# A change to a kernel

A Trainium2 kernel in Tile. Each change is traced through the code before it is run; then its result is given, and at the end why.

## The inputs

From the reference program:

~~~python
kernel_name = 'mk_prb_d1_jaxref_r4_38b7f1'
~~~

The reference program's inputs, by name, type and shape:

~~~text
L0_attn_x: float32 [2, 2048, 256]
L0_attn_time_decay: float32 [256]
L0_attn_time_first: float32 [256]
L0_attn_key_w: float32 [256, 256]
L0_attn_value_w: float32 [256, 256]
L0_attn_recep_w: float32 [256, 256]
L0_attn_out_w: float32 [256, 256]
L0_ffn_gate_w: float32 [8, 256]
L0_ffn_gate_b: float32 [8]
L0_ffn_w1: float32 [8, 256, 256]
L0_ffn_b1: float32 [8, 256]
L0_ffn_w3: float32 [8, 256, 256]
L0_ffn_b3: float32 [8, 256]
L0_ffn_w2: float32 [8, 256, 256]
L0_ffn_b2: float32 [8, 256]
L0_ffn_ws1: float32 [512, 256]
L0_ffn_bs1: float32 [512]
L0_ffn_ws3: float32 [512, 256]
L0_ffn_bs3: float32 [512]
L0_ffn_ws2: float32 [256, 512]
L0_ffn_bs2: float32 [256]
~~~

## The kernel

This version passes the check below.

~~~python
from contextlib import ExitStack
import concourse.bass as bass
import concourse.tile as tile
from concourse import mybir
from concourse.bass import ts
from concourse.masks import make_identity
from concourse._compat import with_exitstack
F32 = mybir.dt.float32
AF = mybir.ActivationFunctionType
ALU = mybir.AluOpType
AX = mybir.AxisListType
PSUM = bass.MemoryType.PSUM
P = 128
B, T, C = 2, 2048, 256
E = 8
I = 256
SI = 512
W = 512
NSTEP = T // W
NC = C // P
NT = W // P
NI = I // P
NSI = SI // P
EPS = 1e-5
V_B1, V_B3, V_BS1, V_BS3, V_TD, V_TF = 0, E * NI, 2 * E * NI, 2 * E * NI + NSI, 2 * E * NI + 2 * NSI, 2 * E * NI + 2 * NSI + NC
NV = V_TF + NC
@with_exitstack
def rwkv_moe_kernel(
    ctx: ExitStack,
    tc: tile.TileContext,
    x: bass.AP,
    vecs: bass.AP,
    w_gate: bass.AP,
    b_gate: bass.AP,
    w_attn: bass.AP,
    w_exp: bass.AP,
    b_out: bass.AP,
    w_sh13: bass.AP,
    w_sh2: bass.AP,
    out: bass.AP,
):
    nc = tc.nc
    const = ctx.enter_context(tc.tile_pool(name="const", bufs=1))
    two = ctx.enter_context(tc.tile_pool(name="two", bufs=2))
    four = ctx.enter_context(tc.tile_pool(name="four", bufs=4))
    one = ctx.enter_context(tc.tile_pool(name="one", bufs=1))
    ps_h = ctx.enter_context(tc.tile_pool(name="ps_h", bufs=4, space=PSUM))
    ps_o = ctx.enter_context(tc.tile_pool(name="ps_o", bufs=2, space=PSUM))
    ps_p = ctx.enter_context(tc.tile_pool(name="ps_p", bufs=2, space=PSUM))
    def fixed(shape, name):
        return const.tile(shape, F32, tag=name, name=name)
    def load_x(s):
        tiles = []
        for b in range(B):
            xt = four.tile([P, NT, C], F32, tag="x", name=f"x_{s}_{b}")
            nc.sync.dma_start(xt, x[b, ts(s, W), :].rearrange("(n p) c -> p n c", p=P))
            tiles.append(xt)
        return tiles
    xs = {0: load_x(0)}
    vec = fixed([P, NV], "vec")
    nc.sync.dma_start(vec, vecs)
    wg = fixed([P, NC, E], "wg")
    nc.sync.dma_start(wg, w_gate.rearrange("p (k e) -> p k e", k=NC))
    bg = fixed([P, E], "bg")
    nc.sync.dma_start(bg, b_gate.partition_broadcast(P))
    wa = {}
    for n, name in enumerate(("wv", "wr", "wo")):
        wa[name] = fixed([P, NC, C], name)
        nc.sync.dma_start(wa[name], w_attn[n].rearrange("p (k d) -> p k d", k=NC))
    we = []
    for e in range(E):
        t = fixed([P, 3, NC, C], f"we{e}")
        nc.sync.dma_start(t, w_exp[e].rearrange("p (m k d) -> p m k d", m=3, k=NC))
        we.append(t)
    ws13 = fixed([P, 2, NC, SI], "ws13")
    nc.sync.dma_start(ws13, w_sh13.rearrange("p (m k i) -> p m k i", m=2, k=NC))
    ws2 = fixed([P, NSI, C], "ws2")
    nc.sync.dma_start(ws2, w_sh2.rearrange("p (k d) -> p k d", k=NSI))
    bo = fixed([P, C], "bo")
    nc.gpsimd.memset(bo, 0.0)
    nc.sync.dma_start(bo[: E + 1, :], b_out)
    ident = fixed([P, P], "ident")
    make_identity(nc, ident)
    zero = fixed([P, 1], "zero")
    nc.gpsimd.memset(zero, 0.0)
    eps = fixed([P, 1], "eps")
    nc.gpsimd.memset(eps, EPS)
    rev = fixed([P, E], "rev")
    for e in range(E):
        nc.gpsimd.memset(rev[:, e : e + 1], float(E - e))
    pad = fixed([P, B * NT, P], "pad")
    nc.gpsimd.memset(pad, 0.0)
    nc.gpsimd.memset(pad[:, :, E : E + 1], 1.0)
    tdp = fixed([P, NC], "tdp")
    nc.vector.tensor_scalar(tdp, vec[:, V_TD : V_TD + NC], 0.0, None, ALU.max)
    st_pp = fixed([P, NC], "st_pp")
    nc.gpsimd.memset(st_pp, -10000.0)
    st_bb = fixed([P, NC], "st_bb")
    nc.gpsimd.memset(st_bb, 0.0)
    st_aa = fixed([P, B, NC], "st_aa")
    nc.gpsimd.memset(st_aa, 0.0)
    xnT, rw, gate, gateT = {}, {}, {}, {}
    def norm(s):
        stats = two.tile([P, B * NT, 6], F32, tag="stats", name=f"stats_{s}")
        mv = two.tile([P, B * NT, 2], F32, tag="mv", name=f"mv_{s}")
        for b in range(B):
            for n in range(NT):
                nc.vector.bn_stats(stats[:, b * NT + n, :], xs[s][b][:, n, :])
                nc.vector.bn_aggr(mv[:, b * NT + n, :], stats[:, b * NT + n, :])
        rstd = two.tile([P, B * NT], F32, tag="rstd", name=f"rstd_{s}")
        nc.scalar.activation(rstd, mv[:, :, 1], AF.Sqrt, bias=eps)
        nc.vector.reciprocal(rstd, rstd)
        for b in range(B):
            yield
            xT = four.tile([P, NC, W], F32, tag="xnT", name=f"xnT_{s}_{b}")
            xnT[s, b] = xT
            tp = [ps_p.tile([P, W], F32, tag="p", name=f"tp_{s}_{b}_{k}") for k in range(NC)]
            for n in range(NT):
                i = b * NT + n
                xn = four.tile([P, C], F32, tag="xn", name=f"xn_{s}_{i}")
                nc.vector.tensor_scalar(
                    xn, xs[s][b][:, n, :], mv[:, i, 0:1], rstd[:, i : i + 1], ALU.subtract, ALU.mult
                )
                for k in range(NC):
                    nc.tensor.transpose(tp[k][:, ts(n, P)], xn[:, ts(k, P)], ident)
            for k in range(NC):
                nc.scalar.copy(xT[:, k, :], tp[k])
    def router(s):
        G = B * NT
        lp = ps_p.tile([P, G, E], F32, tag="p", name=f"lp_{s}")
        for b in range(B):
            for n in range(NT):
                for k in range(NC):
                    nc.tensor.matmul(
                        lp[:, b * NT + n, :], xnT[s, b][:, k, ts(n, P)], wg[:, k, :],
                        start=(k == 0), stop=(k == NC - 1),
                    )
        def small(name, cols=E):
            return two.tile([P, G, cols] if cols > 1 else [P, G], F32, tag=name, name=f"{name}_{s}")
        def over_e(a):
            return a.unsqueeze(2).to_broadcast([P, G, E])
        revb = rev.unsqueeze(1).to_broadcast([P, G, E])
        sc, eq, first, second, rest = (small(n) for n in ("sc", "eq", "first", "second", "rest"))
        m, q = small("m", 1), small("q", 1)
        nc.vector.tensor_tensor(sc, lp, bg.unsqueeze(1).to_broadcast([P, G, E]), ALU.add)
        nc.vector.tensor_reduce(m, sc, AX.X, ALU.max)
        nc.vector.tensor_tensor(sc, sc, over_e(m), ALU.subtract)
        nc.scalar.activation(sc, sc, AF.Exp)
        nc.vector.tensor_reduce(q, sc, AX.X, ALU.add)
        nc.vector.reciprocal(q, q)
        nc.vector.tensor_tensor(sc, sc, over_e(q), ALU.mult)
        def best(of, which):
            nc.vector.tensor_reduce(m, of, AX.X, ALU.max)
            nc.vector.tensor_tensor(eq, of, over_e(m), ALU.is_equal)
            nc.vector.tensor_tensor(eq, eq, revb, ALU.mult)
            nc.vector.tensor_reduce(q, eq, AX.X, ALU.max)
            nc.vector.tensor_tensor(which, revb, over_e(q), ALU.is_equal)
        best(sc, first)
        nc.vector.scalar_tensor_tensor(rest, first, -2.0, sc, ALU.mult, ALU.add)
        best(rest, second)
        g = small("gate")
        nc.vector.tensor_tensor(first, first, second, ALU.add)
        nc.vector.tensor_tensor(g, first, sc, ALU.mult)
        gate[s] = g
        nc.vector.tensor_copy(pad[:, :, :E], g)
        yield
        for b in range(B):
            gp = ps_p.tile([P, W], F32, tag="p", name=f"gp_{s}_{b}")
            for n in range(NT):
                nc.tensor.transpose(gp[:, ts(n, P)], pad[:, b * NT + n, :], ident)
            gT = four.tile([P, W], F32, tag="gT", name=f"gT_{s}_{b}")
            nc.scalar.copy(gT, gp)
            gateT[s, b] = gT
    def decay(s, c):
        td, tf = vec[:, V_TD + c : V_TD + c + 1], vec[:, V_TF + c : V_TF + c + 1]
        def wide(name, pool=two, cols=W):
            return pool.tile([P, cols], F32, tag=name, name=f"{name}_{s}_{c}")
        pp = wide("pp", one, W + 1)
        nc.gpsimd.tensor_copy(pp[:, 0:1], st_pp[:, c : c + 1])
        nc.vector.tensor_tensor_scan(
            pp[:, 1:], tdp[:, c : c + 1].to_broadcast([P, W]), zero.to_broadcast([P, W]),
            pp[:, 0:1], ALU.add, ALU.add,
        )
        nc.gpsimd.tensor_copy(st_pp[:, c : c + 1], pp[:, W:])
        was, now = pp[:, :W], pp[:, 1:]
        e1, e2, e1b, e2b = wide("e1"), wide("e2"), wide("e1b"), wide("e2b")
        nc.gpsimd.tensor_tensor(e1b, was, now, ALU.subtract)
        nc.scalar.activation(e1b, e1b, AF.Exp)
        nc.vector.scalar_tensor_tensor(e2b, was, td, now, ALU.add, ALU.subtract)
        nc.scalar.activation(e2b, e2b, AF.Exp)
        d = wide("d", one)
        nc.vector.scalar_tensor_tensor(d, was, tf, was, ALU.add, ALU.subtract)
        nc.gpsimd.tensor_scalar(e1, d, 0.0, None, ALU.max)
        nc.scalar.activation(e1, e1, AF.Exp, scale=-1.0)
        nc.gpsimd.tensor_scalar(e2, d, 0.0, None, ALU.min)
        nc.scalar.activation(e2, e2, AF.Exp)
        bb = wide("bb", one, W + 1)
        nc.gpsimd.tensor_copy(bb[:, 0:1], st_bb[:, c : c + 1])
        nc.vector.tensor_tensor_scan(bb[:, 1:], e1b, e2b, bb[:, 0:1], ALU.mult, ALU.add)
        nc.gpsimd.tensor_copy(st_bb[:, c : c + 1], bb[:, W:])
        den = wide("den", one)
        nc.gpsimd.tensor_tensor(den, e1, bb[:, :W], ALU.mult)
        nc.vector.tensor_tensor(den, den, e2, ALU.add)
        nc.vector.tensor_scalar(den, den, 1e-6, None, ALU.add)
        nc.vector.reciprocal(den, den)
        nc.vector.scalar_tensor_tensor(e1, e1, 0.5, den, ALU.mult, ALU.mult)
        nc.vector.scalar_tensor_tensor(e2, e2, 0.5, den, ALU.mult, ALU.mult)
        return e1, e2, e1b, e2b
    def attention(s):
        for b in range(B):
            rw[s, b] = four.tile([P, NC, W], F32, tag="rw", name=f"rw_{s}_{b}")
        for c in range(NC):
            of_state, of_v, e1b, e2b = decay(s, c)
            for b in range(B):
                yield
                def wide(name, pool=two, cols=W):
                    return pool.tile([P, cols], F32, tag=name, name=f"{name}_{s}_{b}_{c}")
                vr = []
                for name in ("wv", "wr"):
                    pt = ps_p.tile([P, W], F32, tag="p", name=f"{name}p_{s}_{b}_{c}")
                    for k in range(NC):
                        nc.tensor.matmul(
                            pt, wa[name][:, k, ts(c, P)], xnT[s, b][:, k, :],
                            start=(k == 0), stop=(k == NC - 1),
                        )
                    vr.append(pt)
                v, r = vr
                u = wide("u", one)
                nc.vector.tensor_tensor(u, e2b, v, ALU.mult)
                wkv = wide("wkv")
                nc.vector.tensor_tensor(wkv, of_v, v, ALU.mult)
                th = wide("th")
                nc.scalar.activation(th, r, AF.Tanh, scale=0.5)
                aa = wide("aa", two, W + 1)
                state = st_aa[:, b, c : c + 1]
                nc.gpsimd.tensor_copy(aa[:, 0:1], state)
                nc.vector.tensor_tensor_scan(aa[:, 1:], e1b, u, aa[:, 0:1], ALU.mult, ALU.add)
                nc.gpsimd.tensor_copy(state, aa[:, W:])
                nc.gpsimd.tensor_tensor(aa[:, :W], aa[:, :W], of_state, ALU.mult)
                nc.gpsimd.tensor_tensor(wkv, wkv, aa[:, :W], ALU.add)
                nc.vector.scalar_tensor_tensor(rw[s, b][:, c, :], th, 1.0, wkv, ALU.add, ALU.mult)
    def prep(s):
        if s + 1 < NSTEP:
            xs[s + 1] = load_x(s + 1)
        yield from norm(s)
        yield
        yield from router(s)
        yield
        yield from attention(s)
    def hidden(s, b, w1, w3, n_inner, b1, b3, name):
        xT = xnT[s, b]
        hT = (two if n_inner == NI else one).tile([P, n_inner, W], F32, tag=f"h{n_inner}", name=f"h_{name}")
        for i in range(n_inner):
            p1 = ps_h.tile([P, W], F32, tag="h", name=f"p1_{name}_{i}")
            p3 = ps_h.tile([P, W], F32, tag="h", name=f"p3_{name}_{i}")
            for pt, w in ((p1, w1), (p3, w3)):
                for k in range(NC):
                    nc.tensor.matmul(
                        pt, w[:, k, ts(i, P)], xT[:, k, :], start=(k == 0), stop=(k == NC - 1)
                    )
            si = two.tile([P, W], F32, tag="si", name=f"si_{name}_{i}")
            nc.scalar.activation(si, p1, AF.Silu, bias=vec[:, b1 + i : b1 + i + 1])
            nc.vector.scalar_tensor_tensor(
                hT[:, i, :], p3, vec[:, b3 + i : b3 + i + 1], si, ALU.add, ALU.mult
            )
        return hT
    accs = {}
    def expert(s, b, e):
        hT = hidden(
            s, b, we[e][:, 0], we[e][:, 1], NI, V_B1 + e * NI, V_B3 + e * NI, f"{s}_{b}_{e}"
        )
        def output():
            if e == 0:
                accs[s, b] = two.tile([P, NT, C], F32, tag="acc", name=f"acc_{s}_{b}")
            acc = accs[s, b]
            for half in range(NT // 2):
                po = ps_o.tile([P, 2, C], F32, tag="o", name=f"po_{s}_{b}_{e}_{half}")
                for j in range(2):
                    n = 2 * half + j
                    for i in range(NI):
                        nc.tensor.matmul(
                            po[:, j, :], hT[:, i, ts(n, P)], we[e][:, 2, i, :],
                            start=(i == 0), stop=(i == NI - 1),
                        )
                for j in range(2):
                    n = 2 * half + j
                    nc.vector.scalar_tensor_tensor(
                        acc[:, n, :], po[:, j, :], gate[s][:, b * NT + n, e : e + 1],
                        xs[s][b][:, n, :] if e == 0 else acc[:, n, :], ALU.mult, ALU.add,
                    )
        return output
    def shared(s, b):
        hT = hidden(s, b, ws13[:, 0], ws13[:, 1], NSI, V_BS1, V_BS3, f"{s}_{b}_s")
        def output():
            acc = accs.pop((s, b))
            for half in range(NT // 2):
                po = ps_o.tile([P, 2, C], F32, tag="o", name=f"po_{s}_{b}_s_{half}")
                for j in range(2):
                    n = ts(2 * half + j, P)
                    terms = [(gateT[s, b][:, n], bo)]
                    terms += [(rw[s, b][:, c, n], wa["wo"][:, c, :]) for c in range(NC)]
                    terms += [(hT[:, i, n], ws2[:, i, :]) for i in range(NSI)]
                    for i, (l, r) in enumerate(terms):
                        nc.tensor.matmul(
                            po[:, j, :], l, r, start=(i == 0), stop=(i == len(terms) - 1)
                        )
                both = acc[:, 2 * half : 2 * half + 2, :]
                nc.vector.tensor_tensor(both, po, both, ALU.add)
            nc.sync.dma_start(out[b, ts(s, W), :].rearrange("(n p) c -> p n c", p=P), acc)
        return output
    pending = None
    for _ in prep(0):
        pass
    for s in range(NSTEP):
        ahead = prep(s + 1) if s + 1 < NSTEP else iter(())
        for b in range(B):
            for e in range(E + 1):
                then = expert(s, b, e) if e < E else shared(s, b)
                if pending is not None:
                    pending()
                pending = then
                next(ahead, None)
        for _ in ahead:
            pass
    pending()
def kernel(**inputs):
    import numpy as _np
    import concourse.bacc as _bacc
    import concourse.tile as _tile
    from concourse import mybir as _mybir
    from concourse.bass_utils import run_bass_kernel_spmd as _run
    a = {name: _np.asarray(v) for name, v in inputs.items()}
    attn = {n: a[f"L0_attn_{n}"] for n in ("x", "time_decay", "time_first", "value_w", "recep_w", "out_w")}
    ffn = {n[len("L0_ffn_") :]: v for n, v in a.items() if n.startswith("L0_ffn_")}
    def weights(w):
        o, i = w.shape
        return w.T.reshape(i // P, P, o).transpose(1, 0, 2).reshape(P, -1)
    def columns(v):
        return v.reshape(-1, P).T
    cat = _np.concatenate
    arrays = {
        "x": attn["x"],
        "vecs": cat(
            [columns(v) for v in (ffn["b1"], ffn["b3"], ffn["bs1"], ffn["bs3"], attn["time_decay"], attn["time_first"])],
            axis=1,
        ),
        "w_gate": weights(ffn["gate_w"]),
        "b_gate": ffn["gate_b"],
        "w_attn": _np.stack([weights(attn[n]) for n in ("value_w", "recep_w", "out_w")]),
        "w_exp": _np.stack(
            [cat([weights(ffn[n][e]) for n in ("w1", "w3", "w2")], axis=1) for e in range(E)]
        ),
        "b_out": cat([ffn["b2"], ffn["bs2"][None, :]], axis=0),
        "w_sh13": cat([weights(ffn["ws1"]), weights(ffn["ws3"])], axis=1),
        "w_sh2": weights(ffn["ws2"]),
    }
    nc = _bacc.Bacc("TRN2", target_bir_lowering=False, num_devices=1)
    fed, args = {}, []
    for name, v in arrays.items():
        v = _np.ascontiguousarray(v)
        fed[f"in_{name}_dram"] = v
        args.append(nc.dram_tensor(f"in_{name}_dram", v.shape, _mybir.dt.from_np(v.dtype), kind="ExternalInput").ap())
    args.append(nc.dram_tensor("out_0_dram", (B, T, C), F32, kind="ExternalOutput").ap())
    with _tile.TileContext(nc) as tc:
        rwkv_moe_kernel(tc, *args)
    r = _run(nc, [fed], core_ids=[0])
    return r.results[0]["out_0_dram"]
~~~

## The check

Each version is built for the chip and then run in the instruction-level simulator with its race detector on. The run must end, and the outputs must be finite and agree with the reference within bounds. A version can fail by a data race, a semaphore race, a deadlock, NaN or inf, wrong values, a read of memory that it has not written, or a refusal by the build. The simulator fills memory that was never written with NaN and refuses most reads of bytes that still belong to an earlier tile. Tile gives a tile its slot at its first write; tiles of one tag take their slots in the order in which the code first writes them, while other ready work may be reordered; a deadlock over slots is found when the kernel is built.

## Change 1, to the kernel above

~~~diff
--- before.py
+++ after.py
@@ -2,14 +2,19 @@
 import concourse.bass as bass
 import concourse.tile as tile
 from concourse import mybir
+from concourse.ap import dram_disjoint_views
 from concourse.bass import ts
 from concourse.masks import make_identity
 from concourse._compat import with_exitstack
 F32 = mybir.dt.float32
+I32 = mybir.dt.int32
+U32 = mybir.dt.uint32
 AF = mybir.ActivationFunctionType
 ALU = mybir.AluOpType
 AX = mybir.AxisListType
 PSUM = bass.MemoryType.PSUM
+DRAM = bass.MemoryType.DRAM
+ENG = mybir.EngineType
 P = 128
 B, T, C = 2, 2048, 256
 E = 8
@@ -22,6 +27,9 @@
 NI = I // P
 NSI = SI // P
 EPS = 1e-5
+NCH = B * NSTEP
+G = NCH * NT
+TILES = 2 * B * T // P + E - 1
 V_B1, V_B3, V_BS1, V_BS3, V_TD, V_TF = 0, E * NI, 2 * E * NI, 2 * E * NI + NSI, 2 * E * NI + 2 * NSI, 2 * E * NI + 2 * NSI + NC
 NV = V_TF + NC
 @with_exitstack
@@ -41,46 +49,69 @@
 ):
     nc = tc.nc
     const = ctx.enter_context(tc.tile_pool(name="const", bufs=1))
+    one = ctx.enter_context(tc.tile_pool(name="one", bufs=1))
     two = ctx.enter_context(tc.tile_pool(name="two", bufs=2))
     four = ctx.enter_context(tc.tile_pool(name="four", bufs=4))
-    one = ctx.enter_context(tc.tile_pool(name="one", bufs=1))
+    p_x = ctx.enter_context(tc.tile_pool(name="p_x", bufs=3))
+    p_rw = ctx.enter_context(tc.tile_pool(name="p_rw", bufs=6))
+    p_xT = ctx.enter_context(tc.tile_pool(name="p_xT", bufs=NCH))
+    p_u = ctx.enter_context(tc.tile_pool(name="p_u", bufs=12))
+    dram = ctx.enter_context(tc.tile_pool(name="dram", bufs=1, space=DRAM))
     ps_h = ctx.enter_context(tc.tile_pool(name="ps_h", bufs=4, space=PSUM))
     ps_o = ctx.enter_context(tc.tile_pool(name="ps_o", bufs=2, space=PSUM))
     ps_p = ctx.enter_context(tc.tile_pool(name="ps_p", bufs=2, space=PSUM))
-    def fixed(shape, name):
-        return const.tile(shape, F32, tag=name, name=name)
-    def load_x(s):
-        tiles = []
-        for b in range(B):
-            xt = four.tile([P, NT, C], F32, tag="x", name=f"x_{s}_{b}")
-            nc.sync.dma_start(xt, x[b, ts(s, W), :].rearrange("(n p) c -> p n c", p=P))
-            tiles.append(xt)
-        return tiles
-    xs = {0: load_x(0)}
+    def fixed(shape, name, dtype=F32):
+        return const.tile(shape, dtype, tag=name, name=name)
+    def u(shape, name, dtype=F32):
+        return p_u.tile(shape, dtype, tag="u", name=name)
+    def rows(t, c):
+        return t[c % B, ts(c // B, W), :].rearrange("(n p) c -> p n c", p=P)
+    def flat(t, c):
+        return t[ts(c, W), :].rearrange("(n p) c -> p n c", p=P)
+    def chunk(src, name):
+        t = p_x.tile([P, NT, C], F32, tag="x", name=name)
+        nc.sync.dma_start(t, src)
+        return t
+    xn_d = dram.tile([B * T, C], F32, tag="xn_d", name="xn_d")
+    part_d = dram.tile([B * T, C], F32, tag="part_d", name="part_d")
+    bias_d = dram.tile([2 * E * NI, P], F32, tag="bias_d", name="bias_d")
+    xs_d = dram.tile([TILES * P, C], F32, tag="xs_d", name="xs_d")
+    ys_d = dram.tile([TILES * P, C], F32, tag="ys_d", name="ys_d")
+    xs_views = dram_disjoint_views(xs_d, 2 * G)
     vec = fixed([P, NV], "vec")
     nc.sync.dma_start(vec, vecs)
+    first = {c: chunk(rows(x, c), f"x_{c}") for c in range(2)}
     wg = fixed([P, NC, E], "wg")
     nc.sync.dma_start(wg, w_gate.rearrange("p (k e) -> p k e", k=NC))
     bg = fixed([P, E], "bg")
     nc.sync.dma_start(bg, b_gate.partition_broadcast(P))
-    wa = {}
-    for n, name in enumerate(("wv", "wr", "wo")):
-        wa[name] = fixed([P, NC, C], name)
-        nc.sync.dma_start(wa[name], w_attn[n].rearrange("p (k d) -> p k d", k=NC))
-    we = []
-    for e in range(E):
-        t = fixed([P, 3, NC, C], f"we{e}")
-        nc.sync.dma_start(t, w_exp[e].rearrange("p (m k d) -> p m k d", m=3, k=NC))
-        we.append(t)
     ws13 = fixed([P, 2, NC, SI], "ws13")
     nc.sync.dma_start(ws13, w_sh13.rearrange("p (m k i) -> p m k i", m=2, k=NC))
+    wa = {}
+    def load_attn():
+        for n, name in enumerate(("wv", "wr", "wo")):
+            wa[name] = fixed([P, NC, C], name)
+            nc.sync.dma_start(wa[name], w_attn[n].rearrange("p (k d) -> p k d", k=NC))
     ws2 = fixed([P, NSI, C], "ws2")
-    nc.sync.dma_start(ws2, w_sh2.rearrange("p (k d) -> p k d", k=NSI))
-    bo = fixed([P, C], "bo")
-    nc.gpsimd.memset(bo, 0.0)
-    nc.sync.dma_start(bo[: E + 1, :], b_out)
+    we = fixed([P, E, 3, NC, C], "we")
+    b2 = fixed([P, E, C], "b2")
+    bs2 = fixed([P, C], "bs2")
+    b13 = fixed([P, E, 2, I], "b13")
+    def load_late():
+        nc.sync.dma_start(ws2, w_sh2.rearrange("p (k d) -> p k d", k=NSI))
+        nc.sync.dma_start(bs2, b_out[E, :].partition_broadcast(P))
+        for e in range(E):
+            nc.sync.dma_start(we[:, e], w_exp[e].rearrange("p (m k d) -> p m k d", m=3, k=NC))
+            nc.sync.dma_start(b2[:, e, :], b_out[e, :].partition_broadcast(P))
     ident = fixed([P, P], "ident")
     make_identity(nc, ident)
+    ones = fixed([P, P], "ones")
+    nc.gpsimd.memset(ones, 1.0)
+    before = fixed([P, P], "before")
+    nc.gpsimd.memset(before, 1.0)
+    nc.gpsimd.affine_select(
+        out=before, in_=before, pattern=[[1, P]], compare_op=ALU.is_gt, fill=0.0, base=0, channel_multiplier=-1
+    )
     zero = fixed([P, 1], "zero")
     nc.gpsimd.memset(zero, 0.0)
     eps = fixed([P, 1], "eps")
@@ -88,9 +119,8 @@
     rev = fixed([P, E], "rev")
     for e in range(E):
         nc.gpsimd.memset(rev[:, e : e + 1], float(E - e))
-    pad = fixed([P, B * NT, P], "pad")
-    nc.gpsimd.memset(pad, 0.0)
-    nc.gpsimd.memset(pad[:, :, E : E + 1], 1.0)
+    starts = fixed([P, TILES], "starts")
+    nc.gpsimd.iota(starts, pattern=[[P, TILES]], base=0, channel_multiplier=0, allow_small_or_imprecise_dtypes=True)
     tdp = fixed([P, NC], "tdp")
     nc.vector.tensor_scalar(tdp, vec[:, V_TD : V_TD + NC], 0.0, None, ALU.max)
     st_pp = fixed([P, NC], "st_pp")
@@ -99,49 +129,60 @@
     nc.gpsimd.memset(st_bb, 0.0)
     st_aa = fixed([P, B, NC], "st_aa")
     nc.gpsimd.memset(st_aa, 0.0)
-    xnT, rw, gate, gateT = {}, {}, {}, {}
-    def norm(s):
-        stats = two.tile([P, B * NT, 6], F32, tag="stats", name=f"stats_{s}")
-        mv = two.tile([P, B * NT, 2], F32, tag="mv", name=f"mv_{s}")
-        for b in range(B):
-            for n in range(NT):
-                nc.vector.bn_stats(stats[:, b * NT + n, :], xs[s][b][:, n, :])
-                nc.vector.bn_aggr(mv[:, b * NT + n, :], stats[:, b * NT + n, :])
-        rstd = two.tile([P, B * NT], F32, tag="rstd", name=f"rstd_{s}")
+    score = [fixed([P, G], f"score{w}") for w in range(2)]
+    slot = [fixed([P, G], f"slot{w}", I32) for w in range(2)]
+    owner = fixed([P, TILES], "owner", I32)
+    xnT, rw, hid, sums = {}, {}, {}, {}
+    lp = ps_o.tile([P, G, E], F32, tag="o", name="lp")
+    def norm(c):
+        xt = first.pop(c) if c in first else chunk(rows(x, c), f"x_{c}")
+        stats = two.tile([P, NT, 6], F32, tag="stats", name=f"stats_{c}")
+        mv = two.tile([P, NT, 2], F32, tag="mv", name=f"mv_{c}")
+        for n in range(NT):
+            nc.vector.bn_stats(stats[:, n, :], xt[:, n, :])
+            nc.vector.bn_aggr(mv[:, n, :], stats[:, n, :])
+        rstd = two.tile([P, NT], F32, tag="rstd", name=f"rstd_{c}")
         nc.scalar.activation(rstd, mv[:, :, 1], AF.Sqrt, bias=eps)
         nc.vector.reciprocal(rstd, rstd)
-        for b in range(B):
-            yield
-            xT = four.tile([P, NC, W], F32, tag="xnT", name=f"xnT_{s}_{b}")
-            xnT[s, b] = xT
-            tp = [ps_p.tile([P, W], F32, tag="p", name=f"tp_{s}_{b}_{k}") for k in range(NC)]
-            for n in range(NT):
-                i = b * NT + n
-                xn = four.tile([P, C], F32, tag="xn", name=f"xn_{s}_{i}")
-                nc.vector.tensor_scalar(
-                    xn, xs[s][b][:, n, :], mv[:, i, 0:1], rstd[:, i : i + 1], ALU.subtract, ALU.mult
+        xT = p_xT.tile([P, NC, W], F32, tag="xnT", name=f"xnT_{c}")
+        xnT[c] = xT
+        tp = [ps_p.tile([P, W], F32, tag="p", name=f"tp_{c}_{k}") for k in range(NC)]
+        for n in range(NT):
+            nc.vector.tensor_scalar(
+                xt[:, n, :], xt[:, n, :], mv[:, n, 0:1], rstd[:, n : n + 1], ALU.subtract, ALU.mult
+            )
+            for k in range(NC):
+                nc.tensor.transpose(tp[k][:, ts(n, P)], xt[:, n, ts(k, P)], ident)
+        nc.sync.dma_start(flat(xn_d, c), xt)
+        for k in range(NC):
+            nc.scalar.copy(xT[:, k, :], tp[k])
+        yield
+        for n in range(NT):
+            for k in range(NC):
+                nc.tensor.matmul(
+                    lp[:, c * NT + n, :], xT[:, k, ts(n, P)], wg[:, k, :], start=(k == 0), stop=(k == NC - 1)
                 )
-                for k in range(NC):
-                    nc.tensor.transpose(tp[k][:, ts(n, P)], xn[:, ts(k, P)], ident)
-            for k in range(NC):
-                nc.scalar.copy(xT[:, k, :], tp[k])
-    def router(s):
-        G = B * NT
-        lp = ps_p.tile([P, G, E], F32, tag="p", name=f"lp_{s}")
-        for b in range(B):
-            for n in range(NT):
-                for k in range(NC):
-                    nc.tensor.matmul(
-                        lp[:, b * NT + n, :], xnT[s, b][:, k, ts(n, P)], wg[:, k, :],
-                        start=(k == 0), stop=(k == NC - 1),
-                    )
-        def small(name, cols=E):
-            return two.tile([P, G, cols] if cols > 1 else [P, G], F32, tag=name, name=f"{name}_{s}")
+    def biases():
+        bp = ps_p.tile([2 * E * NI, P], F32, tag="p", name="bp")
+        nc.tensor.transpose(bp, vec[:, : 2 * E * NI], ident)
+        bt = one.tile([2 * E * NI, P], F32, tag="bt", name="bt")
+        nc.scalar.copy(bt, bp)
+        nc.sync.dma_start(bias_d, bt)
+        for m in range(2):
+            part = bias_d[ts(m, E * NI), :].rearrange("(e i) p -> e (i p)", e=E)
+            nc.sync.dma_start(b13[:, :, m, :], part.partition_broadcast(P))
+    def route():
+        def ge(name):
+            return u([P, G, E], name)
         def over_e(a):
             return a.unsqueeze(2).to_broadcast([P, G, E])
+        def small(name, shape=(P, E)):
+            return one.tile(list(shape), F32, tag=name, name=name)
         revb = rev.unsqueeze(1).to_broadcast([P, G, E])
-        sc, eq, first, second, rest = (small(n) for n in ("sc", "eq", "first", "second", "rest"))
-        m, q = small("m", 1), small("q", 1)
+        sc, eq, one1, one2 = (ge(n) for n in ("sc", "eq", "one1", "one2"))
+        both = u([P, E, G], "both")
+        rest = both.rearrange("p e g -> p (e g)").rearrange("p (g e) -> p g e", e=E)
+        m, q = small("m", (P, G)), small("q", (P, G))
         nc.vector.tensor_tensor(sc, lp, bg.unsqueeze(1).to_broadcast([P, G, E]), ALU.add)
         nc.vector.tensor_reduce(m, sc, AX.X, ALU.max)
         nc.vector.tensor_tensor(sc, sc, over_e(m), ALU.subtract)
@@ -149,33 +190,81 @@
         nc.vector.tensor_reduce(q, sc, AX.X, ALU.add)
         nc.vector.reciprocal(q, q)
         nc.vector.tensor_tensor(sc, sc, over_e(q), ALU.mult)
-        def best(of, which):
-            nc.vector.tensor_reduce(m, of, AX.X, ALU.max)
-            nc.vector.tensor_tensor(eq, of, over_e(m), ALU.is_equal)
+        yield
+        def best(of, which, top):
+            nc.vector.tensor_reduce(top, of, AX.X, ALU.max)
+            nc.vector.tensor_tensor(eq, of, over_e(top), ALU.is_equal)
             nc.vector.tensor_tensor(eq, eq, revb, ALU.mult)
             nc.vector.tensor_reduce(q, eq, AX.X, ALU.max)
             nc.vector.tensor_tensor(which, revb, over_e(q), ALU.is_equal)
-        best(sc, first)
-        nc.vector.scalar_tensor_tensor(rest, first, -2.0, sc, ALU.mult, ALU.add)
-        best(rest, second)
-        g = small("gate")
-        nc.vector.tensor_tensor(first, first, second, ALU.add)
-        nc.vector.tensor_tensor(g, first, sc, ALU.mult)
-        gate[s] = g
-        nc.vector.tensor_copy(pad[:, :, :E], g)
+        best(sc, one1, score[0])
+        nc.vector.scalar_tensor_tensor(rest, one1, -2.0, sc, ALU.mult, ALU.add)
+        best(rest, one2, score[1])
         yield
-        for b in range(B):
-            gp = ps_p.tile([P, W], F32, tag="p", name=f"gp_{s}_{b}")
-            for n in range(NT):
-                nc.tensor.transpose(gp[:, ts(n, P)], pad[:, b * NT + n, :], ident)
-            gT = four.tile([P, W], F32, tag="gT", name=f"gT_{s}_{b}")
-            nc.scalar.copy(gT, gp)
-            gateT[s, b] = gT
+        nc.vector.tensor_tensor(
+            both, one1.rearrange("p g e -> p e g"), one2.rearrange("p g e -> p e g"), ALU.add
+        )
+        run = u([P, E, G], "run")
+        nc.vector.tensor_tensor_scan(
+            run.rearrange("p e g -> p (e g)"), both.rearrange("p e g -> p (e g)"),
+            zero.to_broadcast([P, E * G]), 0.0, ALU.add, ALU.add,
+        )
+        last = small("last")
+        nc.vector.tensor_copy(last, run[:, :, G - 1])
+        cp = ps_p.tile([P, 2, E], F32, tag="p", name="cp")
+        nc.tensor.matmul(cp[:, 0, :], ones, last, start=True, stop=True)
+        nc.tensor.matmul(cp[:, 1, :], before, last, start=True, stop=True)
+        upto = small("upto", (P, 3, E))
+        nc.vector.tensor_copy(upto[:, :2, :], cp)
+        nc.vector.tensor_copy(upto[:, 2, :], last)
+        each = small("each", (P, 3, E))
+        nc.vector.tensor_copy(each[:, :, 0:1], upto[:, :, 0:1])
+        nc.vector.tensor_tensor(each[:, :, 1:], upto[:, :, 1:], upto[:, :, : E - 1], ALU.subtract)
+        room_i = one.tile([P, E], I32, tag="room_i", name="room_i")
+        nc.vector.tensor_scalar(room_i, each[:, 0, :], float(P - 1), None, ALU.add)
+        nc.vector.tensor_scalar(room_i, room_i, 7, 7, ALU.logical_shift_right, ALU.logical_shift_left)
+        room = small("room")
+        nc.vector.tensor_copy(room, room_i)
+        end = small("end")
+        nc.vector.tensor_tensor_scan(end, room, zero.to_broadcast([P, E]), 0.0, ALU.add, ALU.add)
+        off = small("off")
+        nc.vector.tensor_tensor(off, end, room, ALU.subtract)
+        nc.vector.tensor_tensor(off, off, each[:, 1, :], ALU.add)
+        nc.vector.tensor_tensor(off, off, upto[:, 2, :], ALU.subtract)
+        nc.vector.tensor_tensor(off, off, each[:, 2, :], ALU.add)
+        nc.vector.tensor_scalar(off, off, -1.0, None, ALU.add)
+        nc.vector.tensor_tensor(run, run, off.unsqueeze(2).to_broadcast([P, E, G]), ALU.add)
+        for which, to in zip((one1, one2), slot):
+            nc.vector.tensor_tensor(eq, which, run.rearrange("p e g -> p g e"), ALU.mult)
+            nc.vector.tensor_reduce(q, eq, AX.X, ALU.add)
+            nc.vector.tensor_copy(to, q)
+        yield
+        past = p_x.tile([P, TILES, E], F32, tag="x", name="past")
+        nc.vector.tensor_tensor(
+            past, end.unsqueeze(1).to_broadcast([P, TILES, E]),
+            starts.unsqueeze(2).to_broadcast([P, TILES, E]), ALU.is_le,
+        )
+        count = small("count", (P, TILES))
+        nc.vector.tensor_reduce(count, past, AX.X, ALU.add)
+        nc.vector.tensor_scalar(owner, count, float(E - 1), None, ALU.min)
+    def scatter(c):
+        xt = chunk(flat(xn_d, c), f"xr_{c}")
+        for n in range(NT):
+            g = c * NT + n
+            for w in range(2):
+                nc.gpsimd.indirect_dma_start(
+                    out=xs_views[2 * g + w],
+                    out_offset=bass.IndirectOffsetOnAxis(ap=slot[w][:, g : g + 1], axis=0),
+                    in_=xt[:, n, :],
+                    in_offset=None,
+                )
+            if n % 2:
+                yield
     def decay(s, c):
         td, tf = vec[:, V_TD + c : V_TD + c + 1], vec[:, V_TF + c : V_TF + c + 1]
-        def wide(name, pool=two, cols=W):
-            return pool.tile([P, cols], F32, tag=name, name=f"{name}_{s}_{c}")
-        pp = wide("pp", one, W + 1)
+        def wide(name, cols=W):
+            return one.tile([P, cols], F32, tag=name, name=f"{name}_{s}_{c}")
+        pp = wide("pp", W + 1)
         nc.gpsimd.tensor_copy(pp[:, 0:1], st_pp[:, c : c + 1])
         nc.vector.tensor_tensor_scan(
             pp[:, 1:], tdp[:, c : c + 1].to_broadcast([P, W]), zero.to_broadcast([P, W]),
@@ -188,17 +277,16 @@
         nc.scalar.activation(e1b, e1b, AF.Exp)
         nc.vector.scalar_tensor_tensor(e2b, was, td, now, ALU.add, ALU.subtract)
         nc.scalar.activation(e2b, e2b, AF.Exp)
-        d = wide("d", one)
-        nc.vector.scalar_tensor_tensor(d, was, tf, was, ALU.add, ALU.subtract)
-        nc.gpsimd.tensor_scalar(e1, d, 0.0, None, ALU.max)
+        nc.vector.scalar_tensor_tensor(e2, was, tf, was, ALU.add, ALU.subtract)
+        nc.gpsimd.tensor_scalar(e1, e2, 0.0, None, ALU.max)
         nc.scalar.activation(e1, e1, AF.Exp, scale=-1.0)
-        nc.gpsimd.tensor_scalar(e2, d, 0.0, None, ALU.min)
+        nc.gpsimd.tensor_scalar(e2, e2, 0.0, None, ALU.min)
         nc.scalar.activation(e2, e2, AF.Exp)
-        bb = wide("bb", one, W + 1)
+        bb = wide("bb", W + 1)
         nc.gpsimd.tensor_copy(bb[:, 0:1], st_bb[:, c : c + 1])
         nc.vector.tensor_tensor_scan(bb[:, 1:], e1b, e2b, bb[:, 0:1], ALU.mult, ALU.add)
         nc.gpsimd.tensor_copy(st_bb[:, c : c + 1], bb[:, W:])
-        den = wide("den", one)
+        den = wide("den")
         nc.gpsimd.tensor_tensor(den, e1, bb[:, :W], ALU.mult)
         nc.vector.tensor_tensor(den, den, e2, ALU.add)
         nc.vector.tensor_scalar(den, den, 1e-6, None, ALU.add)
@@ -206,123 +294,216 @@
         nc.vector.scalar_tensor_tensor(e1, e1, 0.5, den, ALU.mult, ALU.mult)
         nc.vector.scalar_tensor_tensor(e2, e2, 0.5, den, ALU.mult, ALU.mult)
         return e1, e2, e1b, e2b
+    decays = {}
     def attention(s):
-        for b in range(B):
-            rw[s, b] = four.tile([P, NC, W], F32, tag="rw", name=f"rw_{s}_{b}")
-        for c in range(NC):
-            of_state, of_v, e1b, e2b = decay(s, c)
+        for ch in range(NC):
+            if (s, ch) not in decays:
+                decays[s, ch] = decay(s, ch)
+                yield
+            of_state, of_v, e1b, e2b = decays.pop((s, ch))
             for b in range(B):
-                yield
-                def wide(name, pool=two, cols=W):
-                    return pool.tile([P, cols], F32, tag=name, name=f"{name}_{s}_{b}_{c}")
+                c = B * s + b
+                def wide(name, cols=W):
+                    return one.tile([P, cols], F32, tag=name, name=f"{name}_{c}_{ch}")
                 vr = []
                 for name in ("wv", "wr"):
-                    pt = ps_p.tile([P, W], F32, tag="p", name=f"{name}p_{s}_{b}_{c}")
+                    pt = ps_p.tile([P, W], F32, tag="p", name=f"{name}p_{c}_{ch}")
                     for k in range(NC):
                         nc.tensor.matmul(
-                            pt, wa[name][:, k, ts(c, P)], xnT[s, b][:, k, :],
-                            start=(k == 0), stop=(k == NC - 1),
+                            pt, wa[name][:, k, ts(ch, P)], xnT[c][:, k, :], start=(k == 0), stop=(k == NC - 1)
                         )
                     vr.append(pt)
                 v, r = vr
-                u = wide("u", one)
-                nc.vector.tensor_tensor(u, e2b, v, ALU.mult)
+                uu = wide("uu")
+                nc.vector.tensor_tensor(uu, e2b, v, ALU.mult)
                 wkv = wide("wkv")
                 nc.vector.tensor_tensor(wkv, of_v, v, ALU.mult)
                 th = wide("th")
                 nc.scalar.activation(th, r, AF.Tanh, scale=0.5)
-                aa = wide("aa", two, W + 1)
-                state = st_aa[:, b, c : c + 1]
+                aa = wide("aa", W + 1)
+                state = st_aa[:, b, ch : ch + 1]
                 nc.gpsimd.tensor_copy(aa[:, 0:1], state)
-                nc.vector.tensor_tensor_scan(aa[:, 1:], e1b, u, aa[:, 0:1], ALU.mult, ALU.add)
+                nc.vector.tensor_tensor_scan(aa[:, 1:], e1b, uu, aa[:, 0:1], ALU.mult, ALU.add)
                 nc.gpsimd.tensor_copy(state, aa[:, W:])
                 nc.gpsimd.tensor_tensor(aa[:, :W], aa[:, :W], of_state, ALU.mult)
                 nc.gpsimd.tensor_tensor(wkv, wkv, aa[:, :W], ALU.add)
-                nc.vector.scalar_tensor_tensor(rw[s, b][:, c, :], th, 1.0, wkv, ALU.add, ALU.mult)
-    def prep(s):
-        if s + 1 < NSTEP:
-            xs[s + 1] = load_x(s + 1)
-        yield from norm(s)
-        yield
-        yield from router(s)
-        yield
-        yield from attention(s)
-    def hidden(s, b, w1, w3, n_inner, b1, b3, name):
-        xT = xnT[s, b]
-        hT = (two if n_inner == NI else one).tile([P, n_inner, W], F32, tag=f"h{n_inner}", name=f"h_{name}")
-        for i in range(n_inner):
-            p1 = ps_h.tile([P, W], F32, tag="h", name=f"p1_{name}_{i}")
-            p3 = ps_h.tile([P, W], F32, tag="h", name=f"p3_{name}_{i}")
-            for pt, w in ((p1, w1), (p3, w3)):
-                for k in range(NC):
+                rw[c, ch] = p_rw.tile([P, W], F32, tag="rw", name=f"rw_{c}_{ch}")
+                nc.vector.scalar_tensor_tensor(rw[c, ch], th, 1.0, wkv, ALU.add, ALU.mult)
+                yield
+    def hidden(c, i):
+        pts = []
+        for m in range(2):
+            pt = ps_h.tile([P, W], F32, tag="h", name=f"p{m}_{c}_{i}")
+            for k in range(NC):
+                nc.tensor.matmul(
+                    pt, ws13[:, m, k, ts(i, P)], xnT[c][:, k, :], start=(k == 0), stop=(k == NC - 1)
+                )
+            pts.append(pt)
+        si = u([P, W], f"si_{c}_{i}")
+        nc.scalar.activation(si, pts[0], AF.Silu, bias=vec[:, V_BS1 + i : V_BS1 + i + 1])
+        nc.vector.scalar_tensor_tensor(si, pts[1], vec[:, V_BS3 + i : V_BS3 + i + 1], si, ALU.add, ALU.mult)
+        hid[c, i] = si
+    def base(c):
+        t = chunk(rows(x, c), f"xb_{c}")
+        nc.gpsimd.tensor_tensor(t, t, bs2.unsqueeze(1).to_broadcast([P, NT, C]), ALU.add)
+        sums[c] = t
+    def dense_out(c):
+        terms = [(hid.pop((c, i)), ws2[:, i, :]) for i in range(NSI)]
+        terms += [(rw.pop((c, ch)), wa["wo"][:, ch, :]) for ch in range(NC)]
+        for half in range(NT // 2):
+            po = ps_o.tile([P, 2, C], F32, tag="o", name=f"po_{c}_{half}")
+            for j in range(2):
+                for i, (l, r) in enumerate(terms):
                     nc.tensor.matmul(
-                        pt, w[:, k, ts(i, P)], xT[:, k, :], start=(k == 0), stop=(k == NC - 1)
+                        po[:, j, :], l[:, ts(2 * half + j, P)], r, start=(i == 0), stop=(i == len(terms) - 1)
                     )
-            si = two.tile([P, W], F32, tag="si", name=f"si_{name}_{i}")
-            nc.scalar.activation(si, p1, AF.Silu, bias=vec[:, b1 + i : b1 + i + 1])
-            nc.vector.scalar_tensor_tensor(
-                hT[:, i, :], p3, vec[:, b3 + i : b3 + i + 1], si, ALU.add, ALU.mult
+            both = sums[c][:, 2 * half : 2 * half + 2, :]
+            nc.vector.tensor_tensor(both, po, both, ALU.add)
+            yield
+    rowsT, sorted_rows, acts, hidT, results = {}, {}, {}, {}, {}
+    which = {}
+    def tile_rows(j):
+        if j % 2 == 0:
+            n = min(2, TILES - j)
+            t = u([P, n, C], f"xs_{j}")
+            nc.sync.dma_start(t, xs_d[j * P : (j + n) * P, :].rearrange("(n p) c -> p n c", p=P))
+            sorted_rows[j // 2] = t
+        t = sorted_rows[j // 2]
+        tp = ps_p.tile([P, NC, P], F32, tag="p", name=f"xsp_{j}")
+        for k in range(NC):
+            nc.tensor.transpose(tp[:, k, :], t[:, j % 2, ts(k, P)], ident)
+        xT = two.tile([P, NC, P], F32, tag="xsT", name=f"xsT_{j}")
+        nc.scalar.copy(xT, tp)
+        rowsT[j] = xT
+    def tile_hidden(j):
+        ev = nc.values_load(
+            owner[0:1, j : j + 1], engines=[ENG.PE, ENG.DVE], min_val=0, max_val=E - 1,
+            skip_runtime_bounds_check_because="a count of experts, held to the last one",
+        )
+        which[j] = ev
+        xT = rowsT.pop(j)
+        ph = ps_h.tile([P, 2, I], F32, tag="h", name=f"ph_{j}")
+        for k in range(NC):
+            nc.tensor.matmul(
+                ph, xT[:, k, :], we[:, bass.ds(ev, 1), 0:2, k, :], start=(k == 0), stop=(k == NC - 1)
             )
-        return hT
-    accs = {}
-    def expert(s, b, e):
-        hT = hidden(
-            s, b, we[e][:, 0], we[e][:, 1], NI, V_B1 + e * NI, V_B3 + e * NI, f"{s}_{b}_{e}"
-        )
-        def output():
-            if e == 0:
-                accs[s, b] = two.tile([P, NT, C], F32, tag="acc", name=f"acc_{s}_{b}")
-            acc = accs[s, b]
-            for half in range(NT // 2):
-                po = ps_o.tile([P, 2, C], F32, tag="o", name=f"po_{s}_{b}_{e}_{half}")
-                for j in range(2):
-                    n = 2 * half + j
-                    for i in range(NI):
-                        nc.tensor.matmul(
-                            po[:, j, :], hT[:, i, ts(n, P)], we[e][:, 2, i, :],
-                            start=(i == 0), stop=(i == NI - 1),
-                        )
-                for j in range(2):
-                    n = 2 * half + j
-                    nc.vector.scalar_tensor_tensor(
-                        acc[:, n, :], po[:, j, :], gate[s][:, b * NT + n, e : e + 1],
-                        xs[s][b][:, n, :] if e == 0 else acc[:, n, :], ALU.mult, ALU.add,
-                    )
-        return output
-    def shared(s, b):
-        hT = hidden(s, b, ws13[:, 0], ws13[:, 1], NSI, V_BS1, V_BS3, f"{s}_{b}_s")
-        def output():
-            acc = accs.pop((s, b))
-            for half in range(NT // 2):
-                po = ps_o.tile([P, 2, C], F32, tag="o", name=f"po_{s}_{b}_s_{half}")
-                for j in range(2):
-                    n = ts(2 * half + j, P)
-                    terms = [(gateT[s, b][:, n], bo)]
-                    terms += [(rw[s, b][:, c, n], wa["wo"][:, c, :]) for c in range(NC)]
-                    terms += [(hT[:, i, n], ws2[:, i, :]) for i in range(NSI)]
-                    for i, (l, r) in enumerate(terms):
-                        nc.tensor.matmul(
-                            po[:, j, :], l, r, start=(i == 0), stop=(i == len(terms) - 1)
-                        )
-                both = acc[:, 2 * half : 2 * half + 2, :]
-                nc.vector.tensor_tensor(both, po, both, ALU.add)
-            nc.sync.dma_start(out[b, ts(s, W), :].rearrange("(n p) c -> p n c", p=P), acc)
-        return output
-    pending = None
-    for _ in prep(0):
-        pass
-    for s in range(NSTEP):
-        ahead = prep(s + 1) if s + 1 < NSTEP else iter(())
-        for b in range(B):
-            for e in range(E + 1):
-                then = expert(s, b, e) if e < E else shared(s, b)
-                if pending is not None:
-                    pending()
-                pending = then
-                next(ahead, None)
-        for _ in ahead:
+        h = u([P, 2, I], f"h_{j}")
+        nc.vector.tensor_tensor(h, ph, b13[:, bass.ds(ev, 1), :, :], ALU.add)
+        si = two.tile([P, I], F32, tag="sis", name=f"sis_{j}")
+        nc.scalar.activation(si, h[:, 0, :], AF.Silu)
+        nc.vector.tensor_tensor(si, si, h[:, 1, :], ALU.mult)
+        acts[j] = si
+    def tile_hiddenT(j):
+        si = acts.pop(j)
+        tp = ps_p.tile([P, NI, P], F32, tag="p", name=f"hsp_{j}")
+        for i in range(NI):
+            nc.tensor.transpose(tp[:, i, :], si[:, ts(i, P)], ident)
+        hT = two.tile([P, NI, P], F32, tag="hsT", name=f"hsT_{j}")
+        nc.scalar.copy(hT, tp)
+        hidT[j] = hT
+    def tile_out(j):
+        ev, hT = which.pop(j), hidT.pop(j)
+        po = ps_o.tile([P, C], F32, tag="o", name=f"pos_{j}")
+        for i in range(NI):
+            nc.tensor.matmul(po, hT[:, i, :], we[:, bass.ds(ev, 1), 2, i, :], start=(i == 0), stop=(i == NI - 1))
+        n = min(2, TILES - j // 2 * 2)
+        if j % 2 == 0:
+            results[j // 2] = u([P, n, C], f"ys_{j}")
+        y = results[j // 2]
+        nc.vector.tensor_tensor(y[:, j % 2, :], po, b2[:, bass.ds(ev, 1), :], ALU.add)
+        if j % 2 == n - 1:
+            j0 = j // 2 * 2
+            nc.sync.dma_start(ys_d[j0 * P : (j0 + n) * P, :].rearrange("(n p) c -> p n c", p=P), y)
+    def combine(c):
+        for n in range(NT):
+            g = c * NT + n
+            for w in range(2):
+                y = four.tile([P, C], F32, tag="y", name=f"y_{g}_{w}")
+                nc.gpsimd.indirect_dma_start(
+                    out=y, out_offset=None, in_=ys_d,
+                    in_offset=bass.IndirectOffsetOnAxis(ap=slot[w][:, g : g + 1], axis=0),
+                )
+                nc.vector.scalar_tensor_tensor(
+                    sums[c][:, n, :], y, score[w][:, g : g + 1], sums[c][:, n, :], ALU.mult, ALU.add
+                )
+            yield
+    FIRST = 5
+    def chain(*gens):
+        for gen in gens:
+            yield from gen
+    def drain(gen):
+        for _ in gen:
             pass
-    pending()
+    def norms(chunks):
+        for c in chunks:
+            yield from norm(c)
+            yield
+    decays[0, 0] = decay(0, 0)
+    drain(norms(range(2)))
+    early = chain(norms(range(2, NCH)), route())
+    for c in range(2):
+        for i in range(NSI):
+            hidden(c, i)
+            next(early, None)
+            next(early, None)
+        if c == 0:
+            load_attn()
+            load_late()
+    drain(early)
+    biases()
+    base(0)
+    drain(attention(0))
+    scat = chain(*(scatter(c) for c in range(NCH)))
+    att = chain(attention(1), attention(2))
+    for c in range(FIRST):
+        if c >= B:
+            for i in range(NSI):
+                hidden(c, i)
+                next(att, None)
+                next(scat, None)
+        for _ in dense_out(c):
+            next(scat, None)
+            if c < B:
+                next(att, None)
+        nc.sync.dma_start(flat(part_d, c), sums.pop(c))
+        if c + 1 < FIRST:
+            base(c + 1)
+    drain(scat)
+    drain(att)
+    att = attention(NSTEP - 1)
+    tile_rows(0)
+    tile_rows(1)
+    for j in range(TILES + 2):
+        if j < TILES:
+            tile_hidden(j)
+        if j >= 2:
+            tile_out(j - 2)
+        if j + 2 < TILES:
+            tile_rows(j + 2)
+        if 1 <= j <= TILES:
+            tile_hiddenT(j - 1)
+        if j % 12 == 6:
+            next(att, None)
+    drain(att)
+    def finish(c):
+        if c < FIRST:
+            sums[c] = chunk(flat(part_d, c), f"part_{c}")
+        else:
+            base(c)
+        yield from combine(c)
+        if c < FIRST:
+            nc.sync.dma_start(rows(out, c), sums.pop(c))
+    late = [c for c in range(FIRST, NCH)]
+    fin = chain(*(finish(c) for c in (5, 0, 6, 1, 7, 2, 3, 4)))
+    for c in late:
+        for i in range(NSI):
+            hidden(c, i)
+            next(fin, None)
+            next(fin, None)
+        for _ in dense_out(c):
+            pass
+        nc.sync.dma_start(rows(out, c), sums.pop(c))
+    drain(fin)
 def kernel(**inputs):
     import numpy as _np
     import concourse.bacc as _bacc
~~~

### Trace

1. Diff in order.
   - Imports, `I32`, `DRAM`. `NCH = 8`, `G = 32`, `TILES = 2*2*2048/128 + 7 = 71`.
   - Pools: `one`, `two`, `four`; `p_x` (tag x, 3), `p_rw` (rw, 6), `p_xT` (xnT, 8), `p_u` (tag u, 12), and a DRAM pool. The PSUM pools stay 4 + 2 + 2.
   - DRAM tiles: `xn_d`, `part_d`, `bias_d`, `xs_d`, `ys_d`, with `xs_views` for the scatters.
   - Constants: `we` as one tile, `b2`, `bs2`, `b13`, `ones`, `before`, `starts`, `score`, `slot`, `owner`. `pad` and `bo` go.
   - `norm` per chunk, with router matmuls into one `lp` (tag o); `biases`; `route`, a counting sort using u tiles and `cp` (tag p); `scatter`.
   - `decay` and `attention` use single-buffered tags; `rw` is per channel block.
   - `hidden` keeps its result in a u tile until `dense_out`. `base` uses tag x.
   - Per-tile expert path with a register index; `combine` gathers.
   - A new driver order.

2. SBUF space, in bytes per partition.
   - const: vec 176, wg 64, bg 32, ws13 8192, wa 6144, ws2 4096, we 49152, b2 8192, bs2 1024, b13 16384, three 512 squares, small ones 1160. Total 96152.
   - one: routing small tiles and `bt` 1404, decay 14344, attention 8196. Total 23944.
   - two: 6432. four: 4096. p_x: 12288. p_rw: 12288. p_xT: 32768. p_u: 24576.
   - The sum is 212544. Padding small tiles to 32 bytes adds 168 + 88 + 32 = 288, giving 212832. The Trainium skill's SBUF page gives about 208 KiB usable, 212992. It fits on this count, tightly.

3. PSUM. Banks are 4 (h) + 2 (o) + 2 (p) = 8. `lp` is 32*8*4 = 1024 bytes, one bank. Each `lp` group runs k=0 then k=1 before the next group's `start=True`, so no open group loses its bits. It closes.

4. The early driver, run by hand. `norms(range(2, NCH))` yields twice per chunk, so 12 times. The loop calls `hidden(c, i)` and then `next(early, None)` twice, eight times over.
   - Hiddens 1 to 6 consume nexts 1 to 12, all norms.
   - After hidden 7 (`c=1, i=2`), next 13 enters `route` and writes `sc`. Next 14 runs both `best` calls.
   - After hidden 8 (`c=1, i=3`), next 15 runs the scan and slots. Next 16 ends `route`.

5. u tiles by first write. Hiddens 1 to 7 take seven slots through `si = u([P, W], f"si_{c}_{i}")`. Then come `sc`, `eq`, `one1`, `both` (through the view `rest`) and `one2`. That is twelve of twelve. Does hidden 8 get a slot? The last reader of `sc` is `scalar_tensor_tensor(rest, one1, -2.0, sc, ...)`. It needs nothing later, so `sc` is released and hidden 8 takes its slot. Twelve are held again.

6. The next u tile is `run = u([P, E, G], "run")`, first written by the scan. What can be released before that write?
   - `both` is read by that same scan.
   - `one1` and `one2` are read later in `for which, to in zip((one1, one2), slot)`.
   - `eq` is rewritten in that loop from `run`, so its release lies after `run`.
   - The eight `hid` tiles are read only by `dense_out`, through `hid.pop((c, i))`.
   Live: 8 + `eq`, `one1`, `one2`, `both` = 12, and `run` would be the thirteenth.

7. Could the scheduler take `dense_out(0)` ahead of `run` and free four hidden tiles? Its matmuls write `po_0_0` and `po_0_1` in tag o. `lp` releases its slot after the `sc` add, so both are available. They do not need `sums[0]`, which the vector add reads. They do need `rw.pop((c, ch))`, hence `attention(0)`.

8. `attention(0)` writes `wvp_0_0` and `wrp_0_0` in tag p. In that tag's code order `cp` (in `route`) and `bp` come first. `cp` is written by `nc.tensor.matmul(cp[:, 0, :], ones, last, ...)`, with `last` copied from `run[:, :, G - 1]`. So `cp` waits on `run`. Tiles of one tag are first written in code order, so attention's p tiles cannot overtake `cp`.
   The circle: `run` waits for a u slot; a `hid` slot waits for `dense_out`; that waits for `rw`; `rw` waits for a p tile behind `cp`; `cp` waits for `run`. In each `po` tile the second group's matmuls, which read `hid` too, stand behind the first group's `rw` terms, so partial progress does not finish the reads of `hid`. `dense_out(1)` needs `rw[1, ch]` by the same path.

9. Is the p tag avoidable through the precomputed decay? `decays[0, 0]` produces only SBUF factors. `v, r` still come from `ps_p`, so the circle stands.

10. Remaining places, briefly.
   - Padding: 71*128 = 9088 rows of `xs_d` against 8192 scattered rows. `tile_rows` loads whole tiles, so up to 896 rows never written would be read as NaN. `ys_d` padding rows are not gathered, yet NaN would arise on the way. This is a second fault candidate, met only at run time.
   - p_x late: `finish(5)` then `finish(0)` hold two of three slots; the store of 5 follows. It closes with `sums.pop(c)`.
   - p_rw: six slots; chunk 0 to 1 rows take four before `dense_out`. Attention 1 and 2 interleave with consumption in order.
   - The visibility of scatter views to the later load of `xs_d` rests on `dram_disjoint_views`, whose body is not printed.

11. Weighing. The slot circle on tag u holds on every schedule that keeps tag order, and the build would meet it before any value is computed. The NaN padding rows come only at run time. The tight SBUF sum is a lesser build risk. The forecast is a deadlock over slots at `run`.

Verdict before the run: it deadlocks (chance of passing: 6 in 100).

### Result

The version deadlocked.

~~~text
DeadlockException: Deadlock detected!
Tile aa_1_0_705 (needed by I-706, InstTensorCopy from kernel.py::325) is waiting for a slot of tag 'aa' of pool 'one' (bufs=1); all of that tag's slots are held by aa_0_0_685.
Tile pp_1_0_809 (needed by I-810, InstTensorCopy from kernel.py::268) is waiting for a slot of tag 'pp' of pool 'one' (bufs=1); all of that tag's slots are held by pp_0_1_713.
Tile bb_1_0_826 (needed by I-827, InstTensorCopy from kernel.py::286) is waiting for a slot of tag 'bb' of pool 'one' (bufs=1); all of that tag's slots are held by bb_0_1_730.
Tile e1b_0_1_719 (needed by I-721, InstTensorTensor from kernel.py::276) is waiting for a slot of tag 'e1b' of pool 'one' (bufs=1); all of that tag's slots are held by e1b_0_0_157.
Tile e2b_0_1_720 (needed by I-723, InstTensorScalarPtr from kernel.py::278) is waiting for a slot of tag 'e2b' of pool 'one' (bufs=1); all of that tag's slots are held by e2b_0_0_158.
Tile e2_0_1_718 (needed by I-725, InstTensorScalarPtr from kernel.py::280) is waiting for a slot of tag 'e2' of pool 'one' (bufs=1); all of that tag's slots are held by e2_0_0_156.
Tile po_1_0_887 (needed by I-888, InstMatmult from kernel.py::357) is waiting for a slot of tag 'o' of pool 'ps_o' (bufs=2); all of that tag's slots are held by po_0_0_781, po_0_1_837.
Tile run_625 (needed by I-626, InstTensorScalarPtr from kernel.py::208) is waiting for a slot of tag 'u' of pool 'p_u' (bufs=12); all of that tag's slots are held by both_594, eq_591, one1_592, one2_593, si_0_0_263, si_0_1_313, si_0_2_363, si_0_3_413, si_1_0_487, si_1_1_537, si_1_2_587, si_1_3_621.
Tile p0_2_2_1077 (needed by I-1078, InstMatmult from kernel.py::338) is waiting for a slot of tag 'h' of pool 'ps_h' (bufs=4); all of that tag's slots are held by p0_2_0_993, p0_2_1_1036, p1_2_0_996, p1_2_1_1039.
If the tiles on a line above must be live at the same time, raise bufs= for their tag or give some of them another tag.
  line 545, in kernel: with _tile.TileContext(nc) as tc:
~~~

## Trying a fix

Steps 5 to 8 found this fault: `run_625` is the thirteenth tile of tag 'u', whose twelve holders the message lists, eight of them `si_` tiles. `run` needs a slot outside that tag; tag 'x', which `past` already uses, has one without more SBUF.

~~~diff
--- before.py
+++ after.py
@@ -205,5 +205,5 @@
             both, one1.rearrange("p g e -> p e g"), one2.rearrange("p g e -> p e g"), ALU.add
         )
-        run = u([P, E, G], "run")
+        run = p_x.tile([P, E, G], F32, tag="x", name="run")
         nc.vector.tensor_tensor_scan(
             run.rearrange("p e g -> p (e g)"), both.rearrange("p e g -> p (e g)"),
~~~

`run` takes 1024 of a 4096-byte slot, so the SBUF total is unchanged. The normalised chunks before it release their slots after transposes and stores; `past` and `xb_0` follow within three slots. Routing then ends and frees four u slots, and the other waits resolve. The risk is what the deadlock hid: unwritten padding rows of `xs_d`, and the ordering of the scatter views before the sorted loads. Chance of passing: 74 in 100.

The patched version produced NaN or inf.

~~~text
NonfiniteError: xs_d_93 has 40448 nan elements, 61.71875%
~~~

### A second try, on top of the first

The deadlock is gone; the fault it hid now shows, which step 10 named as a candidate. 40448 elements are 158 rows of 256, and 61.71875% makes the read 256 rows: the two-tile load in `tile_rows`. `xs_d` has 9088 rows, the scatters write 8192, and nothing fills the other 896. One expert's rounding leaves at most 127 rows, so 158 need a wholly unused tile, a small neighbouring expert, or scatters that had not landed. The message does not say which. A repair must fill `xs_d` before the scatters and order fill, scatters and loads. The body of `dram_disjoint_views` is not printed, so the scatters name `xs_d` itself, on which all three accesses are tracked. `ys_d` is stored whole and needs no fill.

~~~diff
--- before.py
+++ after.py
@@ -78,5 +78,4 @@
     xs_d = dram.tile([TILES * P, C], F32, tag="xs_d", name="xs_d")
     ys_d = dram.tile([TILES * P, C], F32, tag="ys_d", name="ys_d")
-    xs_views = dram_disjoint_views(xs_d, 2 * G)
     vec = fixed([P, NV], "vec")
     nc.sync.dma_start(vec, vecs)
@@ -115,4 +114,9 @@
     zero = fixed([P, 1], "zero")
     nc.gpsimd.memset(zero, 0.0)
+    blank = u([P, 2, C], "blank")
+    nc.gpsimd.memset(blank, 0.0)
+    for j in range(0, TILES, 2):
+        n = min(2, TILES - j)
+        nc.sync.dma_start(xs_d[j * P : (j + n) * P, :].rearrange("(n p) c -> p n c", p=P), blank[:, :n, :])
     eps = fixed([P, 1], "eps")
     nc.gpsimd.memset(eps, EPS)
@@ -254,5 +258,5 @@
             for w in range(2):
                 nc.gpsimd.indirect_dma_start(
-                    out=xs_views[2 * g + w],
+                    out=xs_d,
                     out_offset=bass.IndirectOffsetOnAxis(ap=slot[w][:, g : g + 1], axis=0),
                     in_=xt[:, n, :],
~~~

Every row of `xs_d` is zero before a scatter reaches it, and each later load waits for the scatters, so padding rows stay finite through the experts and are never gathered. `blank` borrows one u slot, free once its stores end, which need nothing later; no space is added. Scatters to one tile now follow one another, which lengthens the order without closing a circle. Register-indexed experts and values have not yet been reached by a run. Chance of passing: 70 in 100.

The patched version passed the check.

The runs bear out both halves: `run` in tag `x` ends the slot circle, and the fill by `blank`, together with the order tracked on `xs_d`, ends the read of unwritten rows. The message of the first patched run does not tell rows that no scatter writes from rows whose scatter had not landed, so that it showed step 10's candidate is inferred. The results of rows that no scatter writes are never gathered, so for them the fill gives the loads written bytes to read and changes no output. Naming `xs_d` in the scatters was not tested apart, so it is not proven to be needed. The 64 scatters write distinct rows and need no order among themselves, yet they now follow one another; that `xs_views` let them overlap is inferred from the name of `dram_disjoint_views`. The import of `dram_disjoint_views` is left unused. The patched version was not run on a chip.

## Why change 1 failed

Tile's rule decides the first fault: a tile gets its slot at its first write, and tiles of one tag are first written in code order. That the `si` tiles cannot leave because attention's `ps_p` tiles stand behind `cp` follows from that rule and the code; the message does not name `cp`. Before the change the router's scratch had its own tags in `two`, and the `hidden` results had the tags `h2` and `h4`.

The second fault follows another rule: the simulator fills memory that was never written with NaN, so a buffer rounded up to whole tiles needs a fill when whole tiles are loaded. The kernel before the change had no sorted buffer: each expert read full `xnT` chunks.

On a chip. The build stops while the instructions are being ordered, so no program exists and nothing reaches a chip.

On a chip. The build stops while the instructions are being ordered, so no program exists and nothing reaches a chip.

The trace in hindsight. The forecast was right. Steps 5, 6 and 8 decided it. The SBUF doubt of step 2 is answered: the patches add no slot and no fixed tile, and both patched builds reached the simulator. The 896 unscattered rows of step 10 were a second fault, which a run could meet only once the build got through; the patched version fills all of `xs_d`. Step 10's remark on `dram_disjoint_views` stays undecided: its body is not printed, and the patched version no longer calls it.

To carry over. When long-lived results share a pool tag with a phase's scratch tiles, count the live tiles at each first write in code order, and check whether any holder's last reader depends, through data or through another tag's order, on the tile that waits. When a buffer is rounded up to whole tiles, check what writes the rows that the data do not fill.
